# A change to a kernel

A Trainium2 kernel in Tile for eight cores. Each change is traced through the code before it is run; then its result is given, and at the end why.

## The inputs

From the reference program:

~~~python
kernel_name = 'mk_adaln_d2_jaxref_r8_5f5e69'
~~~

The reference program's inputs, by name, type and shape, before any split over the cores:

~~~text
L0_attn_X: bfloat16 [32, 256, 128]
L0_attn_W_q: bfloat16 [128, 128]
L0_attn_W_k: bfloat16 [128, 128]
L0_attn_W_v: bfloat16 [128, 128]
L0_attn_b_q: bfloat16 [128]
L0_attn_b_k: bfloat16 [128]
L0_attn_b_v: bfloat16 [128]
L0_ffn_w_gate: bfloat16 [352, 128]
L0_ffn_w_up: bfloat16 [352, 128]
L0_ffn_w_down: bfloat16 [128, 352]
L0_c: bfloat16 [32, 128]
L0_wmod: bfloat16 [128, 768]
L1_attn_qkv_kernel: bfloat16 [128, 384]
L1_attn_qkv_bias: bfloat16 [1, 384]
L1_ffn_gate_w: bfloat16 [8, 128]
L1_ffn_w1: bfloat16 [8, 128, 704]
L1_ffn_w2: bfloat16 [8, 704, 128]
L1_ffn_w3: bfloat16 [8, 128, 704]
L1_c: bfloat16 [32, 128]
L1_wmod: bfloat16 [128, 768]
~~~

## The kernel

This version passes the check below. Lines that stand in the diff are not repeated here, as marked.

~~~python
import concourse.bass as bass
import concourse.tile as tile
from concourse import mybir
F32 = mybir.dt.float32
F16 = mybir.dt.float16
BF = mybir.dt.bfloat16
I32 = mybir.dt.int32
ALU = mybir.AluOpType
AF = mybir.ActivationFunctionType
AX = mybir.AxisListType
GRID_K = float(0.19 ** 0.5 * 2 ** 11)
GRID_C = float(1.05 * 2 ** 22)
ALL8 = ("core_a", "core_b", "hbm")
def input_shard_spec():
    return {
        "L0_attn_X": (ALL8, None, None),
        "L0_c": (ALL8, None),
        "L1_c": (ALL8, None),
    }
def bc(ap, dim, n):
    shp = list(ap.shape)
    a = ap.unsqueeze(dim)
    shp.insert(dim, n)
    return a.to_broadcast(shp)
def kernel(tc, ins, outs):
    nc = tc.nc
    V, A, G, PE, SP = nc.vector, nc.scalar, nc.gpsimd, nc.tensor, nc.sync
    import contextlib
    es = contextlib.ExitStack()
    with es:
        es.enter_context(nc.allow_low_precision(reason="16-bit operands"))
        es.enter_context(nc.allow_non_contiguous_dma(reason="small strided loads"))
        cst = es.enter_context(tc.tile_pool(name="cst", bufs=1))
# ... lines 34 to 51 stand in the diff
        bq_b = stp.tile([128, 2], BF, name="bq_b")
        for i, k in enumerate(("q", "k")):
            SP.dma_start(out=bq_b[:, i:i + 1], in_=ins["L0_attn_b_" + k][:].rearrange("(d o) -> d o", o=1))
        bv_b = cst.tile([1, 128], BF, name="bv_b")
        SP.dma_start(out=bv_b[:], in_=ins["L0_attn_b_v"][:].rearrange("(o d) -> o d", o=1))
        wgu_b = stp.tile([88, 8, 128], BF, name="wgu_b")
        SP.dma_start(out=wgu_b[:, 0:4, :], in_=ins["L0_ffn_w_gate"][:, :].rearrange("(c p) d -> p c d", p=88))
        SP.dma_start(out=wgu_b[:, 4:8, :], in_=ins["L0_ffn_w_up"][:, :].rearrange("(c p) d -> p c d", p=88))
        wd_b = stp.tile([128, 352], BF, name="wd_b")
        SP.dma_start(out=wd_b[:], in_=ins["L0_ffn_w_down"][:, :])
        SP.dma_start(out=wm_b[:, 1, :], in_=ins["L1_wmod"][:, :])
        wqkv_b = stp.tile([128, 384], BF, name="wqkv_b")
        SP.dma_start(out=wqkv_b[:], in_=ins["L1_attn_qkv_kernel"][:, :])
        b1_b = stp.tile([128, 3], BF, name="b1_b")
        for i in range(3):
            SP.dma_start(out=b1_b[:, i:i + 1], in_=ins["L1_attn_qkv_bias"][:, :].rearrange("o (j t e) -> t j e o", j=16, t=3)[i].flatten_outer_dims() if False else
                         ins["L1_attn_qkv_bias"][:, :].rearrange("o (j t e) -> t j (e o)", j=16, t=3)[i], allow_slow_non_contiguous=True)
        gwT = cst.tile([128, 4], BF, name="gwT")
        SP.dma_start(out=gwT[:], in_=ins["L1_ffn_gate_w"][0:4, :].rearrange("e d -> d e"), allow_slow_non_contiguous=True)
        w1 = cst.tile([128, 4, 704], BF, name="w1")
        w3 = cst.tile([128, 4, 704], BF, name="w3")
        w2 = cst.tile([128, 22, 128], BF, name="w2")
        for e in range(4):
            SP.dma_start(out=w1[:, e, :], in_=ins["L1_ffn_w1"][e])
            SP.dma_start(out=w3[:, e, :], in_=ins["L1_ffn_w3"][e])
        for e in range(4):
            ep, o = divmod(e, 2)
            base = ep * 11 + o * 5
            SP.dma_start(out=w2[:, base:base + 5, :], in_=ins["L1_ffn_w2"][e, 0:640, :].rearrange("(c p) d -> p c d", p=128))
            SP.dma_start(out=w2[64 * o:64 * o + 64, ep * 11 + 10, :], in_=ins["L1_ffn_w2"][e, 640:704, :])
        idf = cst.tile([128, 128], F32, name="idf")
        G.memset(idf[:], 1.0)
        G.affine_select(out=idf[:], in_=idf[:], compare_op=ALU.is_equal, fill=0.0, base=0, pattern=[[-1, 128]], channel_multiplier=1)
        idh = cst.tile([128, 128], F16, name="idh")
        V.tensor_copy(out=idh[:], in_=idf[:])
        idb = cst.tile([128, 128], BF, name="idb")
        V.tensor_copy(out=idb[:], in_=idf[:])
        mkf = stp.tile([128, 64], F32, name="mkf")
        G.iota(mkf[:], pattern=[[1, 16], [16, 4]], base=0, channel_multiplier=0, allow_small_or_imprecise_dtypes=True)
        tpf = stp.tile([128, 1], F32, name="tpf")
        pti = stp.tile([128, 3], I32, name="pti")
        G.iota(pti[:, 0:1], pattern=[[0, 1]], base=0, channel_multiplier=1)
        V.tensor_scalar(out=pti[:, 1:2], in0=pti[:, 0:1], scalar1=3, scalar2=4, op0=ALU.bitwise_and, op1=ALU.logical_shift_left)
        V.tensor_scalar(out=pti[:, 2:3], in0=pti[:, 0:1], scalar1=2, scalar2=15, op0=ALU.logical_shift_right, op1=ALU.bitwise_and)
# ... lines 96 to 142 stand in the diff
        V.tensor_scalar(out=bqf[:, 0:1], in0=bqf[:, 0:1], scalar1=qsc, scalar2=None, op0=ALU.mult)
        w1q = cst.tile([128, 3, 16, 8], BF, name="w1q")
        G.tensor_copy(out=w1q[:], in_=wqkv_b[:].rearrange("p (j t e) -> p t j e", j=16, t=3))
        b1f = cst.tile([128, 3], F32, name="b1f")
# ... lines 147 to 161 stand in the diff
            V.reciprocal(out=iv, in_=sc)
# ... lines 163 to 193 stand in the diff
        X2 = X3 = X1
        OUT = cst.tile([128, 8, 128], BF, name="OUT")
        def ln_stats(src, T):
            st = sm.tile([128, T, 6], F32, tag="st", name="st")
            for t in range(T):
                V.bn_stats(out=st[:, t, :], in_=src[:, t, :])
            mv = sm.tile([128, 6, T], F32, tag="mv", name="mv")
            V.tensor_tensor(out=mv[:, 0, :], in0=st[:, :, 1], in1=st[:, :, 4], op=ALU.subtract)
            V.tensor_tensor(out=mv[:, 1, :], in0=st[:, :, 1], in1=st[:, :, 4], op=ALU.add)
            V.tensor_tensor(out=mv[:, 2, :], in0=st[:, :, 2], in1=st[:, :, 5], op=ALU.add)
            V.tensor_tensor(out=mv[:, 0, :], in0=mv[:, 0, :], in1=mv[:, 0, :], op=ALU.mult)
            V.scalar_tensor_tensor(out=mv[:, 2, :], in0=mv[:, 0, :], scalar=32.0, in1=mv[:, 2, :], op0=ALU.mult, op1=ALU.add)
            V.tensor_scalar(out=mv[:, 2, :], in0=mv[:, 2, :], scalar1=1.0 / 128, scalar2=1e-5, op0=ALU.mult, op1=ALU.add)
# ... lines 207 to 313 stand in the diff
            for t in range(4):
                A.activation(out=xn[:, t, :], in_=src[:, t, :], func=AF.Identity, scale=rstd[:, t:t + 1], bias=nmr[:, t:t + 1])
            pt = bank(P, "ptl", (128, 512), F16)
            for t in range(4):
                PE.transpose(pt[:, t * 128:(t + 1) * 128], xn[:, t, :], idh[:])
            for b in range(2):
                bb = 2 * P + b
                V.tensor_scalar(out=dst[:, b * 256:(b + 1) * 256], in0=pt[:, b * 256:(b + 1) * 256],
                                scalar1=FM[1][:, sl, bb:bb + 1], scalar2=FM[1][:, sh, bb:bb + 1], op0=ALU.mult, op1=ALU.add)
        def l1_attn(P):
            t0 = 4 * P
            hT = wk.tile([128, 512], F16, tag="hTh", name="hTa")
            ln_to_T(X2[:, t0:t0 + 4, :], P, 0, 1, hT)
            qd = wk.tile([128, 3, 512], F16, tag="qd", bufs=1, name="qd")
            for i in range(3):
                pq = bank(P, "pq1")
                PE.matmul(pq[:], lhsT=w1q[:, i, :, :], rhs=hT[:], start=True, stop=True)
                A.activation(out=qd[:, i, :], in_=pq[:], func=AF.Identity, scale=1.0 / 16 if i == 0 else 1.0, bias=b1f[:, i:i + 1])
            dq = dr.tile([3, 128, 512], F16, tag="dq", name="dq")
            SP.dma_start(out=dq[:].rearrange("i p t -> p i t"), in_=qd[:])
            qt = QKVT[P]
            for g in range(4):
# ... lines 336 to 342 stand in the diff
            for q8 in range(4):
                pvt = bank(P, "pvt", (128, 8, 128), F16)
                for u in range(8):
                    hk = q8 * 8 + u
# ... lines 347 to 353 stand in the diff
            for hu in range(2):
                p1s, p2s = [], []
# ... lines 356 to 362 stand in the diff
                    for hl in range(4):
                        hh = hu * 4 + hl
                        s1 = bank(P, "s1")
                        for k in range(4):
                            n = (4 - k) * 64
                            for ab in range(2):
                                g = gp * 2 + ab
                                lw = kr[32 * g:32 * g + 8, 0, hh * 4 + k, :, :].rearrange("e j r -> e (j r)")
                                rv = qt[32 * g:32 * g + 8, 0, :, hh * 16 + 4 * k:hh * 16 + 16].rearrange("e j (c r) -> e c j r", r=4)
                                if k == 2:
                                    o = s2[64 * ab:64 * ab + 64, hl, :]
                                else:
                                    o = s1[64 * ab:64 * ab + 64, offs[k]:offs[k] + n]
                                PE.matmul(o, lhsT=lw, rhs=rv, start=True, stop=True)
                        A.activation(out=p1[:, hl, :], in_=s1[:], func=AF.Exp)
                    A.activation(out=p2[:], in_=s2[:], func=AF.Exp)
                    p1v = p1[:, :, 0:128].rearrange("p h (a s) -> p h a s", a=2)
# ... lines 380 to 386 stand in the diff
                        hl = h2 * 2 + hq
                        hh = hu * 4 + hl
                        for k in range(4):
                            n = (4 - k) * 64
                            for g in range(4):
                                gp, ab = divmod(g, 2)
                                if k == 2:
                                    rv = p2s[gp][64 * ab:64 * ab + 64, hl, :]
                                else:
                                    rv = p1s[gp][64 * ab:64 * ab + 64, hl, offs[k]:offs[k] + n]
                                c0 = ((hh * 4 + k) * 4 + g) * 16
                                PE.matmul(av[32 * g:32 * g + 32, hq, 256 - n:256], lhsT=vp[64 * ab:64 * ab + 64, c0:c0 + 32], rhs=rv, start=(k == 0), stop=(k == 3))
# ... lines 399 to 414 stand in the diff
                V.scalar_tensor_tensor(out=on[:, c], in0=oT[:, 0, c], scalar=FM[1][:, 2, 2 * P + b:2 * P + b + 1], in1=rs[:, c], op0=ALU.mult, op1=ALU.mult)
            pt = bank(P, "ptx")
            for t in range(4):
                PE.transpose(pt[:, t * 128:(t + 1) * 128], on[:, t * 128:(t + 1) * 128], idf[:])
            V.tensor_tensor(out=X3[:, t0:t0 + 4, :], in0=pt[:].rearrange("p (t d) -> p t d", t=4), in1=X2[:, t0:t0 + 4, :], op=ALU.add)
        def l1_moe(P):
            t0 = 4 * P
            hT = wk.tile([128, 512], F16, tag="hTh", name="hTm")
            ln_to_T(X3[:, t0:t0 + 4, :], P, 3, 4, hT)
            pl = bank(P, "pl")
            for t in range(4):
                PE.matmul(pl[:, t * 4:t * 4 + 4], lhsT=hT[:, t * 128:(t + 1) * 128], rhs=gwT[:], start=True, stop=True)
            lg = sm.tile([128, 4, 4], F32, tag="lg", name="lg")
            V.tensor_copy(out=lg[:], in_=pl[:, 0:16].rearrange("p (t e) -> p t e", e=4))
            rk = sm.tile([128, 4, 4], F32, tag="rk", name="rk")
            cm = sm.tile([128, 4, 3], F32, tag="cm", name="cm")
            V.memset(rk[:, :, 0:1], 3.0)
            V.memset(rk[:, :, 1:2], 2.0)
            V.memset(rk[:, :, 2:3], 1.0)
            V.memset(rk[:, :, 3:4], 0.0)
            for d in (1, 2, 3):
                n = 4 - d
                V.tensor_tensor(out=cm[:, :, 0:n], in0=lg[:, :, 0:n], in1=lg[:, :, d:4], op=ALU.is_ge)
                V.tensor_tensor(out=rk[:, :, 0:n], in0=rk[:, :, 0:n], in1=cm[:, :, 0:n], op=ALU.subtract)
                V.tensor_tensor(out=rk[:, :, d:4], in0=rk[:, :, d:4], in1=cm[:, :, 0:n], op=ALU.add)
            mx = sm.tile([128, 4], F32, tag="mx", name="mx")
            ex = sm.tile([128, 4, 4], F32, tag="ex", name="ex")
            V.tensor_scalar(out=rk[:], in0=rk[:], scalar1=1.5, scalar2=0.5, op0=ALU.is_lt, op1=ALU.mult)
            V.tensor_tensor(out=ex[:], in0=rk[:], in1=lg[:], op=ALU.mult)
            V.tensor_reduce(out=mx[:], in_=ex[:], axis=AX.X, op=ALU.add)
# ... lines 445 to 451 stand in the diff
            ht = wk.tile([128, 512], F16, tag="ht", name="ht")
            A.activation(out=ht[:], in_=pth[:], func=AF.Copy)
            xe = wk.tile([128, 4, 4, 128], F16, tag="xe", bufs=1, name="xe")
            for t in range(4):
                dg = wk.tile([128, 4, 128], F16, tag="dg", name="dg")
                for e in range(4):
                    G.tensor_scalar(out=dg[:, e, :], in0=idh[:], scalar1=ex[:, t, e:e + 1], scalar2=0.0, op0=ALU.mult, op1=ALU.add)
# ... lines 459 to 470 stand in the diff
                    e = 2 * ep + cc // 5
                    hc = (cc % 5) * 128
                    PE.matmul(pg[:], lhsT=w1[:, e, hc:hc + 128], rhs=hT[:], start=True, stop=True)
                    PE.matmul(pu[:], lhsT=w3[:, e, hc:hc + 128], rhs=xe[:, e, :, :], start=True, stop=True)
                else:
                    PE.matmul(pg[:], lhsT=wl[:, 0, ep, :], rhs=hT[:], start=True, stop=True)
                    for o in range(2):
                        PE.matmul(pu[64 * o:64 * o + 64, :], lhsT=wl[:, 1, ep, 64 * o:64 * o + 64], rhs=xe[:, 2 * ep + o, :, :], start=True, stop=True)
                sl = wk.tile([128, 512], F16, tag="sl", name="sl", bufs=2)
                A.activation(out=sl[:], in_=pg[:], func=AF.Silu)
# ... lines 481 to 488 stand in the diff
            for t in range(4):
                PE.transpose(pt[:, t * 128:(t + 1) * 128], ys[:, t * 128:(t + 1) * 128], idf[:])
            V.tensor_tensor(out=OUT[:, t0:t0 + 4, :], in0=pt[:].rearrange("p (t d) -> p t d", t=4), in1=X3[:, t0:t0 + 4, :], op=ALU.add)
        def exchange(P):
            with tc.collective(replica_groups=[list(range(8))], shared_outs=[every[P][:]], sems=1) as cc:
                (recv,) = cc.sems
                cc.remote_dma_broadcast_einops(every[P][:].rearrange("p r t d -> p r (t d)"), OUT[:, 4 * P:4 * P + 4, :].rearrange("p t d -> p (t d)"), remote_sem=recv, repeat="R p f -> S p R f")
                cc.wait_inc(recv, 16, acquire=[every[P][:]])
# ... lines 497 to 512 stand in the diff
        for P in range(2):
            q = late.tile([128, 3, 16, 128], F16, name=f"qkvt{P}")
            G.memset(q[:, 1:3, :, :], 0.0)
            QKVT.append(q)
            v = late.tile([128, 32 * 64 + 16], BF, name=f"vp{P}")
# ... lines 518 to 526 stand in the diff
~~~

## The check

Each version is built for the chip and then run in the instruction-level simulator with its race detector on. The run must end, and the outputs must be finite and agree with the reference within bounds. A version can fail by a data race, a semaphore race, a deadlock, NaN or inf, wrong values, a read of memory that it has not written, or a refusal by the build. The simulator fills memory that was never written with NaN and refuses most reads of bytes that still belong to an earlier tile. Tile gives a tile its slot at its first write; tiles of one tag take their slots in the order in which the code first writes them, while other ready work may be reordered; a deadlock over slots is found when the kernel is built.

## Change 1, to the kernel above

~~~diff
--- before.py
+++ after.py
@@ -34,18 +34,20 @@
         wk = es.enter_context(tc.tile_pool(name="wk", bufs=2))
         sm = es.enter_context(tc.tile_pool(name="sm", bufs=4))
         dr = es.enter_context(tc.tile_pool(name="dr", bufs=2, space=bass.MemoryType.DRAM))
-        ps = es.enter_context(tc.tile_pool(name="ps", bufs=4, space=bass.MemoryType.PSUM))
+        ps = es.enter_context(tc.tile_pool(name="ps", bufs=8, space=bass.MemoryType.PSUM))
         stc = contextlib.ExitStack()
         stp = stc.enter_context(tc.tile_pool(name="stp", bufs=1))
         def bank(P, name, shape=(128, 512), dt=F32):
-            return ps.tile(list(shape), dt, tag=f"g{P}", name=name)
+            return ps.tile(list(shape), dt, tag="g", name=name)
         xb = cst.tile([128, 8, 128], BF, name="xb")
-        SP.dma_start(out=xb[:], in_=ins["L0_attn_X"][:, :, :].flatten_outer_dims().rearrange("(t p) d -> p t d", p=128))
+        xv = ins["L0_attn_X"][:, :, :].flatten_outer_dims().rearrange("(t p) d -> p t d", p=128)
         cT = stp.tile([128, 2, 4], BF, name="cT")
+        wm_b = stp.tile([128, 2, 768], BF, name="wm_b")
         SP.dma_start(out=cT[:, 0, :], in_=ins["L0_c"][:, :].rearrange("b d -> d b"), allow_slow_non_contiguous=True)
+        A.dma_start(out=xb[:, 0:2, :], in_=xv[:, 0:2, :])
+        SP.dma_start(out=wm_b[:, 0, :], in_=ins["L0_wmod"][:, :])
         SP.dma_start(out=cT[:, 1, :], in_=ins["L1_c"][:, :].rearrange("b d -> d b"), allow_slow_non_contiguous=True)
-        wm_b = stp.tile([128, 2, 768], BF, name="wm_b")
-        SP.dma_start(out=wm_b[:, 0, :], in_=ins["L0_wmod"][:, :])
+        SP.dma_start(out=xb[:, 2:8, :], in_=xv[:, 2:8, :])
         wq_b = stp.tile([128, 3, 128], BF, name="wq_b")
         for i, k in enumerate(("q", "k", "v")):
             SP.dma_start(out=wq_b[:, i, :], in_=ins["L0_attn_W_" + k][:, :])
@@ -96,47 +98,58 @@
         V.tensor_tensor(out=tpf[:], in0=pti[:, 1:2], in1=pti[:, 2:3], op=ALU.add)
         mk = cst.tile([128, 64], BF, name="mk")
         V.tensor_scalar(out=mk[:], in0=mkf[:], scalar1=tpf[:, 0:1], scalar2=None, op0=ALU.is_ge)
-        oh = stp.tile([4, 4, 128], F32, name="oh")
-        G.memset(oh[:], 1.0)
-        G.affine_select(out=oh[:], in_=oh[:], compare_op=ALU.is_equal, fill=0.0, base=0, pattern=[[-1, 4], [0, 128]], channel_multiplier=1)
+        ohf = stp.tile([12, 3, 4, 128], F32, name="ohf")
+        G.memset(ohf[:], 1.0)
+        G.affine_select(out=ohf[:], in_=ohf[:], compare_op=ALU.is_equal, fill=0.0, base=0, pattern=[[-4, 3], [-1, 4], [0, 128]], channel_multiplier=1)
+        oh = stp.tile([12, 4, 128], BF, name="oh")
+        G.tensor_tensor(out=oh[:], in0=ohf[:, 0], in1=ohf[:, 1], op=ALU.add)
+        G.tensor_tensor(out=oh[:], in0=oh[:], in1=ohf[:, 2], op=ALU.add)
         ones1 = cst.tile([1, 128], BF, name="ones1")
         G.memset(ones1[:], 1.0)
-        sT = stp.tile([128, 2, 4], F32, name="sT")
-        A.activation(out=sT[:], in_=cT[:], func=AF.Tanh, scale=0.5)
-        V.scalar_tensor_tensor(out=sT[:], in0=sT[:], scalar=1.0, in1=cT[:], op0=ALU.add, op1=ALU.mult)
-        V.tensor_scalar(out=sT[:], in0=sT[:], scalar1=0.5, scalar2=None, op0=ALU.mult)
-        wm = stp.tile([128, 2, 768], F32, name="wm")
-        A.activation(out=wm[:, 0, :], in_=wm_b[:, 0, :], func=AF.Copy)
-        G.tensor_copy(out=wm[:, 1, :], in_=wm_b[:, 1, :])
-        FM = []
-        for l in range(2):
+        def split3(src, dst, shape):
+            r = stp.tile(shape, F32, name="r3")
+            V.tensor_copy(out=dst(0), in_=src)
+            V.tensor_tensor(out=r[:], in0=src, in1=dst(0), op=ALU.subtract)
+            V.tensor_copy(out=dst(1), in_=r[:])
+            V.tensor_tensor(out=r[:], in0=r[:], in1=dst(1), op=ALU.subtract)
+            V.tensor_copy(out=dst(2), in_=r[:])
+        FM = [cst.tile([128, 6, 4], F32, name=f"fm{l}") for l in range(2)]
+        def modulation(l):
+            sT = stp.tile([128, 4], F32, name="sT")
+            A.activation(out=sT[:], in_=cT[:, l, :], func=AF.Tanh, scale=0.5)
+            V.scalar_tensor_tensor(out=sT[:], in0=sT[:], scalar=1.0, in1=cT[:, l, :], op0=ALU.add, op1=ALU.mult)
+            V.tensor_scalar(out=sT[:], in0=sT[:], scalar1=0.5, scalar2=None, op0=ALU.mult)
+            s3 = stp.tile([128, 3, 4], BF, name="s3")
+            split3(sT[:], lambda i: s3[:, i, :], [128, 4])
             pf = bank(1, "pf")
             for c in range(6):
-                PE.matmul(pf[:, c * 4:(c + 1) * 4], lhsT=wm[:, l, c * 128:(c + 1) * 128], rhs=sT[:, l, :], start=True, stop=True)
-            fm = cst.tile([128, 6, 4], F32, name=f"fm{l}")
-            V.tensor_copy(out=fm[:], in_=pf[:, 0:24].rearrange("p (c b) -> p c b", b=4))
-            V.tensor_scalar(out=fm[:, 1, :], in0=fm[:, 1, :], scalar1=1.0, scalar2=None, op0=ALU.add)
-            V.tensor_scalar(out=fm[:, 4, :], in0=fm[:, 4, :], scalar1=1.0, scalar2=None, op0=ALU.add)
-            for c in (2, 5):
-                sg = sm.tile([128, 4], F32, tag="sg", name="sg")
-                V.tensor_scalar(out=sg[:], in0=fm[:, c, :], scalar1=0.0, scalar2=2.0, op0=ALU.is_ge, op1=ALU.mult)
-                ab = sm.tile([128, 4], F32, tag="ab", name="ab")
-                V.scalar_tensor_tensor(out=ab[:], in0=fm[:, c, :], scalar=-1.0, in1=fm[:, c, :], op0=ALU.mult, op1=ALU.max)
-                V.tensor_scalar(out=ab[:], in0=ab[:], scalar1=0.25, scalar2=None, op0=ALU.max)
-                V.scalar_tensor_tensor(out=fm[:, c, :], in0=sg[:], scalar=-1.0, in1=ab[:], op0=ALU.add, op1=ALU.mult)
-            FM.append(fm)
-        rowp = bank(1, "rowp")
-        rows = stp.tile([4, 4, 128], F32, name="rows")
-        for i, c in enumerate((2, 3, 4, 5)):
-            PE.transpose(rowp[0:4, i * 128:(i + 1) * 128], FM[0][:, c, :], idf[:])
-        V.tensor_copy(out=rows[:], in_=rowp[0:4, :].rearrange("p (c d) -> p c d", c=4))
+                PE.matmul(pf[:, c * 12:(c + 1) * 12], lhsT=wm_b[:, l, c * 128:(c + 1) * 128], rhs=s3[:], start=True, stop=True)
+            fm = FM[l]
+            V.tensor_reduce(out=fm[:], in_=pf[:, 0:72].rearrange("p (c i b) -> p c b i", i=3, b=4), axis=AX.X, op=ALU.add)
+            f2 = fm[:, 1:5:3, :]
+            V.tensor_scalar(out=f2, in0=f2, scalar1=1.0, scalar2=None, op0=ALU.add)
+            f2 = fm[:, 2:6:3, :]
+            sg = stp.tile([128, 2, 4], F32, name="sg")
+            V.tensor_scalar(out=sg[:], in0=f2, scalar1=0.0, scalar2=2.0, op0=ALU.is_ge, op1=ALU.mult)
+            ab = stp.tile([128, 2, 4], F32, name="ab")
+            V.scalar_tensor_tensor(out=ab[:], in0=f2, scalar=-1.0, in1=f2, op0=ALU.mult, op1=ALU.max)
+            V.tensor_scalar(out=ab[:], in0=ab[:], scalar1=0.25, scalar2=None, op0=ALU.max)
+            V.scalar_tensor_tensor(out=f2, in0=sg[:], scalar=-1.0, in1=ab[:], op0=ALU.add, op1=ALU.mult)
         MB = cst.tile([128, 4, 4, 128], F32, name="MB")
-        for b in range(4):
-            pb = bank(1, "pb")
-            PE.matmul(pb[:], lhsT=oh[:, b, :], rhs=rows[:], start=True, stop=True)
-            A.activation(out=MB[:, :, b, :], in_=pb[:].rearrange("p (c d) -> p c d", c=4), func=AF.Copy)
+        def mod_rows():
+            f3 = stp.tile([128, 4, 3, 4], BF, name="f3")
+            split3(FM[0][:, 2:6, :], lambda i: f3[:, :, i, :], [128, 4, 4])
+            rowp = bank(1, "rowp", (12, 4, 128), BF)
+            rows = stp.tile([12, 4, 128], BF, name="rows")
+            for c in range(4):
+                PE.transpose(rowp[:, c, :], f3[:, c, :, :].rearrange("p i b -> p (i b)"), idb[:])
+            V.tensor_copy(out=rows[:], in_=rowp[:])
+            for b in range(4):
+                pb = bank(1, "pb")
+                PE.matmul(pb[:], lhsT=oh[:, b, :], rhs=rows[:], start=True, stop=True)
+                A.activation(out=MB[:, :, b, :], in_=pb[:].rearrange("p (c d) -> p c d", c=4), func=AF.Copy)
         wqf = cst.tile([128, 3, 128], F32, name="wqf")
-        V.tensor_copy(out=wqf[:], in_=wq_b[:])
+        G.tensor_copy(out=wqf[:], in_=wq_b[:])
         bqf = cst.tile([128, 2], F32, name="bqf")
         V.tensor_copy(out=bqf[:], in_=bq_b[:])
         qsc = float(128 ** -0.5)
@@ -147,15 +160,16 @@
         V.tensor_copy(out=b1f[:], in_=b1_b[:])
         V.tensor_scalar(out=b1f[:, 0:1], in0=b1f[:, 0:1], scalar1=1.0 / 16, scalar2=None, op0=ALU.mult)
         wl = cst.tile([128, 2, 2, 128], BF, name="wl")
-        for ep in range(2):
-            for o in range(2):
-                G.tensor_copy(out=wl[:, 0, ep, 64 * o:64 * o + 64], in_=w1[:, 2 * ep + o, 640:704])
-                G.tensor_copy(out=wl[:, 1, ep, 64 * o:64 * o + 64], in_=w3[:, 2 * ep + o, 640:704])
+        def moe_weights():
+            for ep in range(2):
+                for o in range(2):
+                    G.tensor_copy(out=wl[:, 0, ep, 64 * o:64 * o + 64], in_=w1[:, 2 * ep + o, 640:704])
+                    G.tensor_copy(out=wl[:, 1, ep, 64 * o:64 * o + 64], in_=w3[:, 2 * ep + o, 640:704])
         def quant(src, dst, P, nb, st, bf16_src=False, twice=False, en=None, em=None):
             en, em = en or V, em or V
             n = nb * 16
             s3 = src.rearrange("p (b k) -> p b k", k=16)
-            am = wk.tile([128, 3, 64], F32, tag=f"qam{st}", name="am")[:P]
+            am = wk.tile([128, 3, 64], F32, tag="qam", bufs=3, name="am")[:P]
             sc, iv, am = am[:, 0, 0:nb], am[:, 1, 0:nb], am[:, 2, 0:nb]
             V.tensor_reduce(out=am, in_=s3, axis=AX.X, op=ALU.max, apply_absolute_value=True)
             V.tensor_scalar(out=sc, in0=am, scalar1=1.0 / 6.0, scalar2=2e-12 if twice else 1e-12, op0=ALU.mult, op1=ALU.max)
@@ -163,31 +177,32 @@
             if bf16_src:
                 V.tensor_scalar(out=iv, in0=iv, scalar1=1.0 - 2.0 ** -20, scalar2=None, op0=ALU.mult)
             G.tensor_scalar(out=sc, in0=sc, scalar1=-0.5 if twice else -1.0, scalar2=0.0, op0=ALU.mult, op1=ALU.add)
-            xn = wk.tile([128, 704], F32, tag=f"qxn{st}", bufs=1, name="xn")[:P, 0:n]
+            xn = wk.tile([128, 704], F32, tag="qxn", bufs=2, name="xn")[:P, 0:n]
             en.tensor_tensor(out=xn.rearrange("p (b k) -> p b k", k=16), in0=s3, in1=bc(iv, 2, 16), op=ALU.mult)
-            sq = wk.tile([128, 704], F32, tag=f"qsq{st}", bufs=1, name="sq")[:P, 0:n]
+            sq = wk.tile([128, 704], F32, tag="qsq", bufs=2, name="sq")[:P, 0:n]
             A.activation(out=sq, in_=xn, func=AF.Square, scale=GRID_K)
             V.scalar_tensor_tensor(out=xn, in0=sq, scalar=GRID_C, in1=xn, op0=ALU.add, op1=ALU.add)
-            nq = wk.tile([128, 704], F16, tag=f"qnq{st}", bufs=1, name="nq")[:P, 0:n]
+            nq = wk.tile([128, 704], F16, tag="qnq", bufs=2, name="nq")[:P, 0:n]
             V.scalar_tensor_tensor(out=nq, in0=sq, scalar=GRID_C, in1=xn, op0=ALU.add, op1=ALU.subtract)
             em.tensor_tensor(out=dst.rearrange("p (b k) -> p b k", k=16), in0=nq.rearrange("p (b k) -> p b k", k=16), in1=bc(sc, 2, 16), op=ALU.mult)
-        wguq = stp.tile([88, 8, 128], F32, name="wguq")
-        for h in range(2):
-            quant(wgu_b[:, 4 * h:4 * h + 4, :].rearrange("p c d -> p (c d)"), wguq[:, 4 * h:4 * h + 4, :].rearrange("p c d -> p (c d)"), 88, 32, 1, True, em=G)
-        wdq = stp.tile([128, 32 + 352], F16, name="wdq")
-        quant(wd_b[:], wdq[:, 32:384], 128, 22, 1, True, em=G)
         wgT = cst.tile([128, 704], F32, name="wgT")
-        for h in range(2):
-            pw = bank(1, "pw")
-            for c in range(4):
-                PE.transpose(pw[:, c * 88:(c + 1) * 88], wguq[:, h * 4 + c, :], idf[0:88, 0:88])
-            A.activation(out=wgT[:, h * 352:(h + 1) * 352], in_=pw[:, 0:352], func=AF.Copy)
         wdT = cst.tile([128, 3, 128], F16, name="wdT")
-        pwd = bank(1, "pwd", (128, 3, 128), F16)
-        for c, k0 in enumerate((0, 128, 224)):
-            PE.transpose(pwd[:, c, :], wdq[:, 32 + k0:32 + k0 + 128], idh[:])
-        A.activation(out=wdT[:], in_=pwd[:], func=AF.Copy)
-        G.memset(wdT[0:32, 2, :], 0.0)
+        def ffn_weights():
+            wguq = stp.tile([88, 8, 128], F32, name="wguq")
+            for h in range(2):
+                quant(wgu_b[:, 4 * h:4 * h + 4, :].rearrange("p c d -> p (c d)"), wguq[:, 4 * h:4 * h + 4, :].rearrange("p c d -> p (c d)"), 88, 32, 1, True, em=G)
+            wdq = stp.tile([128, 32 + 352], F16, name="wdq")
+            quant(wd_b[:], wdq[:, 32:384], 128, 22, 1, True, em=G)
+            for h in range(2):
+                pw = bank(1, "pw")
+                for c in range(4):
+                    PE.transpose(pw[:, c * 88:(c + 1) * 88], wguq[:, h * 4 + c, :], idf[0:88, 0:88])
+                A.activation(out=wgT[:, h * 352:(h + 1) * 352], in_=pw[:, 0:352], func=AF.Copy)
+            pwd = bank(1, "pwd", (128, 3, 128), F16)
+            for c, k0 in enumerate((0, 128, 224)):
+                PE.transpose(pwd[:, c, :], wdq[:, 32 + k0:32 + k0 + 128], idh[:])
+            A.activation(out=wdT[:], in_=pwd[:], func=AF.Copy)
+            G.memset(wdT[0:32, 2, :], 0.0)
         mhalf = cst.tile([128, 4], F32, name="mhalf")
         G.memset(mhalf[:], -0.5)
         X1 = cst.tile([128, 8, 128], F32, name="X1")
@@ -207,107 +222,93 @@
             G.tensor_tensor(out=mv[:, 4, :], in0=mv[:, 2, :], in1=mhalf[:, 0:T], op=ALU.pow)
             V.scalar_tensor_tensor(out=mv[:, 5, :], in0=mv[:, 1, :], scalar=-0.5, in1=mv[:, 4, :], op0=ALU.mult, op1=ALU.mult)
             return mv[:, 4, :], mv[:, 5, :]
-        def l0_attn(P):
-            t0 = 4 * P
-            rstd, nmr = ln_stats(xb[:, t0:t0 + 4, :], 4)
-            xn = wk.tile([128, 4, 128], F32, tag=f"f{P}", bufs=7, name="xn0")
-            for t in range(4):
+        def ft(name, shape=(128, 256), dt=F32):
+            return wk.tile(list(shape), dt, tag="f", bufs=24, name=name)
+        def l0_attn(b):
+            t0 = 2 * b
+            rstd, nmr = ln_stats(xb[:, t0:t0 + 2, :], 2)
+            xn = ft("xn0", (128, 2, 128))
+            for t in range(2):
                 A.activation(out=xn[:, t, :], in_=xb[:, t0 + t, :], func=AF.Identity, scale=rstd[:, t:t + 1], bias=nmr[:, t:t + 1])
-            pt = bank(P, "pt")
-            for t in range(4):
+            pt = bank(0, "pt", (128, 256))
+            for t in range(2):
                 PE.transpose(pt[:, t * 128:(t + 1) * 128], xn[:, t, :], idf[:])
-            hT = wk.tile([128, 512], F32, tag=f"f{P}", bufs=7, name="hT0")
-            for b in range(2):
-                V.tensor_scalar(out=hT[:, b * 256:(b + 1) * 256], in0=pt[:, b * 256:(b + 1) * 256],
-                                scalar1=FM[0][:, 1, 2 * P + b:2 * P + b + 1], scalar2=FM[0][:, 0, 2 * P + b:2 * P + b + 1], op0=ALU.mult, op1=ALU.add)
-            yield
+            hT = ft("hT0")
+            V.tensor_scalar(out=hT[:], in0=pt[:], scalar1=FM[0][:, 1, b:b + 1], scalar2=FM[0][:, 0, b:b + 1], op0=ALU.mult, op1=ALU.add)
             qk = []
-            for i in range(2):
-                pq = bank(P, "pq")
-                PE.matmul(pq[:], lhsT=wqf[:, i, :], rhs=hT[:], start=True, stop=True)
-                o = wk.tile([128, 512], F32, tag=f"f{P}", bufs=7, name="qk")
-                A.activation(out=o[:], in_=pq[:], func=AF.Identity, scale=qsc if i == 0 else 1.0, bias=bqf[:, i:i + 1])
+            pq = bank(0, "pq", (128, 2, 256))
+            for i in range(2):
+                PE.matmul(pq[:, i, :], lhsT=wqf[:, i, :], rhs=hT[:], start=True, stop=True)
+                o = ft("qk")
+                A.activation(out=o[:], in_=pq[:, i, :], func=AF.Identity, scale=qsc if i == 0 else 1.0, bias=bqf[:, i:i + 1])
                 qk.append(o)
-            pv = bank(P, "pv")
-            for t in range(4):
-                PE.matmul(pv[:, t * 128:(t + 1) * 128], lhsT=hT[:, t * 128:(t + 1) * 128], rhs=wqf[:, 2, :], start=True, stop=False)
-                PE.matmul(pv[:, t * 128:(t + 1) * 128], lhsT=ones1[:], rhs=bv_b[:], start=False, stop=True)
-            vt = wk.tile([128, 2, 2, 128], F32, tag=f"f{P}", bufs=7, name="vt0")
-            V.tensor_tensor(out=vt[:], in0=pv[:].rearrange("p (b t d) -> p b t d", b=2, t=2), in1=bc(MB[:, 0, 2 * P:2 * P + 2, :], 2, 2), op=ALU.mult)
-            yield
-            for b in range(2):
-                pS = bank(P, "pS")
+            pv = bank(0, "pv", (128, 2, 128))
+            for t in range(2):
+                PE.matmul(pv[:, t, :], lhsT=hT[:, t * 128:(t + 1) * 128], rhs=wqf[:, 2, :], start=True, stop=False)
+                PE.matmul(pv[:, t, :], lhsT=ones1[:], rhs=bv_b[:], start=False, stop=True)
+            vt = ft("vt0", (128, 2, 128))
+            V.tensor_tensor(out=vt[:], in0=pv[:], in1=bc(MB[:, 0, b, :], 1, 2), op=ALU.mult)
+            pS = bank(0, "pS", (128, 2, 256))
+            for i in range(2):
+                PE.matmul(pS[:, i, :], lhsT=qk[0][:, i * 128:(i + 1) * 128], rhs=qk[1][:], start=True, stop=True)
+            nm = sm.tile([128, 2], F32, tag="nm", name="nm")
+            V.tensor_reduce(out=nm[:], in_=pS[:], axis=AX.X, op=ALU.max, negate=True)
+            ss = sm.tile([128, 2], F32, tag="ss", name="ss")
+            pe = [ft("pe") for _ in range(2)]
+            for i in range(2):
+                A.activation(out=pe[i][:], in_=pS[:, i, :], func=AF.Exp, bias=nm[:, i:i + 1], accum_out=ss[:, i:i + 1])
+            V.reciprocal(out=ss[:], in_=ss[:])
+            pT = bank(0, "pT", (128, 2, 256))
+            pts = [ft("pts") for _ in range(2)]
+            for tcb in range(2):
                 for i in range(2):
-                    c0 = b * 256 + i * 128
-                    PE.matmul(pS[:, i * 256:(i + 1) * 256], lhsT=qk[0][:, c0:c0 + 128], rhs=qk[1][:, b * 256:(b + 1) * 256], start=True, stop=True)
-                nm = sm.tile([128, 2], F32, tag="nm", name="nm")
-                V.tensor_reduce(out=nm[:], in_=pS[:].rearrange("p (i t) -> p i t", i=2), axis=AX.X, op=ALU.max, negate=True)
-                ss = sm.tile([128, 2], F32, tag="ss", name="ss")
-                pe = wk.tile([128, 2, 256], F32, tag=f"f{P}", bufs=7, name="pe")
-                for i in range(2):
-                    A.activation(out=pe[:, i, :], in_=pS[:, i * 256:(i + 1) * 256], func=AF.Exp, bias=nm[:, i:i + 1], accum_out=ss[:, i:i + 1])
-                V.reciprocal(out=ss[:], in_=ss[:])
-                yield
-                pT = bank(P, "pT")
+                    PE.transpose(pT[:, tcb, i * 128:(i + 1) * 128], pe[i][:, tcb * 128:(tcb + 1) * 128], idf[:])
+                A.activation(out=pts[tcb][:], in_=pT[:, tcb, :], func=AF.Copy)
+            po = bank(0, "po", (128, 2, 128))
+            for i in range(2):
                 for tcb in range(2):
-                    for i in range(2):
-                        PE.transpose(pT[:, tcb * 256 + i * 128:tcb * 256 + (i + 1) * 128], pe[:, i, tcb * 128:(tcb + 1) * 128], idf[:])
-                pts = wk.tile([128, 2, 256], F32, tag=f"f{P}", bufs=7, name="pts")
-                A.activation(out=pts[:], in_=pT[:].rearrange("p (i t) -> p i t", i=2), func=AF.Copy)
-                po = bank(P, "po")
-                for i in range(2):
-                    for tcb in range(2):
-                        PE.matmul(po[:, i * 128:(i + 1) * 128], lhsT=pts[:, tcb, i * 128:(i + 1) * 128], rhs=vt[:, b, tcb, :], start=(tcb == 0), stop=(tcb == 1))
-                for i in range(2):
-                    tt = t0 + 2 * b + i
-                    V.scalar_tensor_tensor(out=X1[:, tt, :], in0=po[:, i * 128:(i + 1) * 128], scalar=ss[:, i:i + 1], in1=xb[:, tt, :], op0=ALU.mult, op1=ALU.add)
-                yield
-        def l0_ffn(P):
-            t0 = 4 * P
-            rstd, nmr = ln_stats(X1[:, t0:t0 + 4, :], 4)
-            xn = wk.tile([128, 2, 2, 128], F32, tag=f"f{P}", bufs=7, name="xn1")
-            for t in range(4):
-                A.activation(out=xn[:, t // 2, t % 2, :], in_=X1[:, t0 + t, :], func=AF.Identity, scale=rstd[:, t:t + 1], bias=nmr[:, t:t + 1])
-            G.tensor_tensor(out=xn[:], in0=xn[:], in1=bc(MB[:, 2, 2 * P:2 * P + 2, :], 2, 2), op=ALU.mult)
-            G.tensor_tensor(out=xn[:], in0=xn[:], in1=bc(MB[:, 1, 2 * P:2 * P + 2, :], 2, 2), op=ALU.add)
-            hq = wk.tile([128, 512], F32, tag=f"f{P}", bufs=7, name="hq")
-            quant(xn[:].rearrange("p b t d -> p (b t d)"), hq[:], 128, 32, P)
-            pt = bank(P, "pt1")
-            for t in range(4):
+                    PE.matmul(po[:, i, :], lhsT=pts[tcb][:, i * 128:(i + 1) * 128], rhs=vt[:, tcb, :], start=(tcb == 0), stop=(tcb == 1))
+            for i in range(2):
+                V.scalar_tensor_tensor(out=X1[:, t0 + i, :], in0=po[:, i, :], scalar=ss[:, i:i + 1], in1=xb[:, t0 + i, :], op0=ALU.mult, op1=ALU.add)
+        def l0_ffn(b):
+            t0 = 2 * b
+            rstd, nmr = ln_stats(X1[:, t0:t0 + 2, :], 2)
+            xn = ft("xn1", (128, 2, 128))
+            for t in range(2):
+                A.activation(out=xn[:, t, :], in_=X1[:, t0 + t, :], func=AF.Identity, scale=rstd[:, t:t + 1], bias=nmr[:, t:t + 1])
+            G.tensor_tensor(out=xn[:], in0=xn[:], in1=bc(MB[:, 2, b, :], 1, 2), op=ALU.mult)
+            G.tensor_tensor(out=xn[:], in0=xn[:], in1=bc(MB[:, 1, b, :], 1, 2), op=ALU.add)
+            hq = ft("hq")
+            quant(xn[:].rearrange("p t d -> p (t d)"), hq[:], 128, 16, 0, em=G)
+            pt = bank(0, "pt1", (128, 256))
+            for t in range(2):
                 PE.transpose(pt[:, t * 128:(t + 1) * 128], hq[:, t * 128:(t + 1) * 128], idf[:])
-            hT = wk.tile([128, 512], F32, tag=f"f{P}", bufs=7, name="hT1")
+            hT = ft("hT1")
             A.activation(out=hT[:], in_=pt[:], func=AF.Copy)
-            yield
-            for tp in range(2):
-                h2 = wk.tile([128, 2, 352], F32, tag=f"h2{P}", name="h2", bufs=1)
-                for i in range(2):
-                    t = 2 * tp + i
-                    pg = bank(P, "pg")
-                    pu = bank(P, "pu")
-                    PE.matmul(pg[:, 0:352], lhsT=hT[:, t * 128:(t + 1) * 128], rhs=wgT[:, 0:352], start=True, stop=True)
-                    PE.matmul(pu[:, 0:352], lhsT=hT[:, t * 128:(t + 1) * 128], rhs=wgT[:, 352:704], start=True, stop=True)
-                    sg = wk.tile([128, 352], F32, tag="sg", name="sgf")
-                    A.activation(out=sg[:], in_=pg[:, 0:352], func=AF.Tanh, scale=0.5)
-                    V.scalar_tensor_tensor(out=sg[:], in0=sg[:], scalar=1.0, in1=pg[:, 0:352], op0=ALU.add, op1=ALU.mult)
-                    V.tensor_tensor(out=h2[:, i, :], in0=sg[:], in1=pu[:, 0:352], op=ALU.mult)
-                yield
-                h2q = wk.tile([128, 2, 352], F16, tag="h2q", name="h2q")
-                quant(h2[:].rearrange("p i k -> p (i k)"), h2q[:].rearrange("p i k -> p (i k)"), 128, 44, P, twice=True)
-                yield
-                pf = bank(P, "pffn", (128, 256))
-                for i in range(2):
-                    t = 2 * tp + i
-                    ph = bank(P, "ph", (128, 3, 128), F16)
-                    for c, k0 in enumerate((0, 128, 224)):
-                        PE.transpose(ph[:, c, :], h2q[:, i, k0:k0 + 128], idh[:])
-                    hk = wk.tile([128, 3, 128], F16, tag="hk", name="hk")
-                    A.activation(out=hk[:], in_=ph[:], func=AF.Copy)
-                    for c in range(3):
-                        PE.matmul(pf[:, i * 128:(i + 1) * 128], lhsT=hk[:, c, :], rhs=wdT[:, c, :], start=(c == 0), stop=(c == 2))
-                tm = wk.tile([128, 2, 128], F32, tag="tm", name="tm")
-                V.tensor_tensor(out=tm[:], in0=pf[:].rearrange("p (t d) -> p t d", t=2), in1=bc(MB[:, 3, 2 * P + tp, :], 1, 2), op=ALU.mult)
-                G.tensor_tensor(out=X2[:, t0 + 2 * tp:t0 + 2 * tp + 2, :], in0=tm[:], in1=X1[:, t0 + 2 * tp:t0 + 2 * tp + 2, :], op=ALU.add)
-                yield
+            h2 = wk.tile([128, 2, 352], F32, tag="h2", name="h2")
+            for t in range(2):
+                pg = bank(0, "pg")
+                pu = bank(0, "pu")
+                PE.matmul(pg[:, 0:352], lhsT=hT[:, t * 128:(t + 1) * 128], rhs=wgT[:, 0:352], start=True, stop=True)
+                PE.matmul(pu[:, 0:352], lhsT=hT[:, t * 128:(t + 1) * 128], rhs=wgT[:, 352:704], start=True, stop=True)
+                sg = wk.tile([128, 352], F32, tag="sg", name="sgf")
+                A.activation(out=sg[:], in_=pg[:, 0:352], func=AF.Tanh, scale=0.5)
+                V.scalar_tensor_tensor(out=sg[:], in0=sg[:], scalar=1.0, in1=pg[:, 0:352], op0=ALU.add, op1=ALU.mult)
+                V.tensor_tensor(out=h2[:, t, :], in0=sg[:], in1=pu[:, 0:352], op=ALU.mult)
+            h2q = wk.tile([128, 2, 352], F16, tag="h2q", name="h2q")
+            quant(h2[:].rearrange("p i k -> p (i k)"), h2q[:].rearrange("p i k -> p (i k)"), 128, 44, 0, twice=True, em=G)
+            pf = bank(0, "pffn", (128, 256))
+            for i in range(2):
+                ph = bank(0, "ph", (128, 3, 128), F16)
+                for c, k0 in enumerate((0, 128, 224)):
+                    PE.transpose(ph[:, c, :], h2q[:, i, k0:k0 + 128], idh[:])
+                hk = wk.tile([128, 3, 128], F16, tag="hk", name="hk")
+                A.activation(out=hk[:], in_=ph[:], func=AF.Copy)
+                for c in range(3):
+                    PE.matmul(pf[:, i * 128:(i + 1) * 128], lhsT=hk[:, c, :], rhs=wdT[:, c, :], start=(c == 0), stop=(c == 2))
+            tm = ft("tm", (128, 2, 128))
+            V.tensor_tensor(out=tm[:], in0=pf[:].rearrange("p (t d) -> p t d", t=2), in1=bc(MB[:, 3, b, :], 1, 2), op=ALU.mult)
+            G.tensor_tensor(out=X2[:, t0:t0 + 2, :], in0=tm[:], in1=X1[:, t0:t0 + 2, :], op=ALU.add)
         def ln_to_T(src, P, sh, sl, dst):
             rstd, nmr = ln_stats(src, 4)
             xn = wk.tile([128, 4, 128], F16, tag="xnh", name="xnh")
@@ -336,7 +337,6 @@
                 SP.dma_start(out=qt[32 * g:32 * g + 8, :, :, :].rearrange("e i j t -> e (i j) t"),
                              in_=dq[:].rearrange("i (j e) t -> e (i j) t", e=8)[:, :, g * 128:(g + 1) * 128])
             vp = VP[P]
-            yield
             kr = wk.tile([128, 2, 32, 16, 4], F16, tag="kr", name="kr", bufs=2)
             for i in range(2):
                 G.tensor_copy(out=kr[:, i, :, :, :], in_=qt[:, 1 + i, :, :].rearrange("p j (k r) -> p k j r", r=4))
@@ -347,7 +347,6 @@
                     for a in range(2):
                         PE.transpose(pvt[64 * a:64 * a + 64, u, :], kr[:, 1, hk, :, :].rearrange("p j r -> p (j r)"), idh[:])
                 V.tensor_copy(out=vp[:, 0:2048].rearrange("p (u g e) -> p u g e", g=4, e=16)[:, q8 * 8:(q8 + 1) * 8, :, 0:8], in_=pvt[:].rearrange("p u (g e) -> p u g e", g=4)[:, :, :, 0:8])
-            yield
             os_ = wk.tile([128, 16, 128], BF, tag="os", bufs=1, name="os")
             mk4 = bc(mk[:], 1, 4)
             offs = {3: 0, 0: 64, 1: 320}
@@ -356,7 +355,6 @@
                 for gp in range(2):
                     p1 = wk.tile([128, 4, 512], BF, tag="p1", name="p1")
                     p2 = wk.tile([128, 4, 128], BF, tag="p2", name="p2")
-                    yield
                     p1s.append(p1)
                     p2s.append(p2)
                     s2 = bank(P, "s2", (128, 4, 128))
@@ -380,7 +378,6 @@
                     V.tensor_tensor(out=p1v, in0=p1v, in1=bc(mk4, 2, 2), op=ALU.mult)
                     V.tensor_tensor(out=p1[:, :, 320:384], in0=p1[:, :, 320:384], in1=mk4, op=ALU.mult)
                     V.tensor_tensor(out=p2[:, :, 0:64], in0=p2[:, :, 0:64], in1=mk4, op=ALU.mult)
-                yield
                 for h2 in range(2):
                     av = bank(P, "av", (128, 2, 256))
                     for hq in range(2):
@@ -399,16 +396,14 @@
                     hb = (hu * 4 + h2 * 2) * 16
                     V.tensor_copy(out=os_[:, :, hb:hb + 32].rearrange("p j (c r) -> p c j r", r=4),
                                   in_=av[:].rearrange("p h (c j r) -> p (h c) j r", c=4, r=4))
-            yield
             do = dr.tile([16, 16, 4, 128], BF, tag="do", name="do")
             for g in range(4):
                 SP.dma_start(out=do[:, :, g, :].rearrange("j o t -> o j t"), in_=os_[32 * g:32 * g + 16, :, :])
             oT = wk.tile([128, 2, 512], BF, tag="oT", name="oT")
             for i in range(2):
                 SP.dma_start(out=oT[:, i, :], in_=do[:, 8 * i:8 * i + 8, :, :].rearrange("j e g t -> j e (g t)"))
-            yield
-            on = wk.tile([128, 512], F32, tag=f"f{P}", bufs=7, name="on")
-            rs = wk.tile([128, 512], F32, tag=f"f{P}", bufs=7, name="rs")
+            on = wk.tile([128, 512], F32, tag="f2", bufs=3, name="on")
+            rs = wk.tile([128, 512], F32, tag="f2", bufs=3, name="rs")
             V.reciprocal(out=rs[:], in_=oT[:, 1, :])
             for b in range(2):
                 c = slice(b * 256, (b + 1) * 256)
@@ -445,7 +440,6 @@
             V.tensor_tensor(out=ex[:], in0=lg[:], in1=bc(mx[:], 2, 4), op=ALU.subtract)
             A.activation(out=ex[:], in_=ex[:], func=AF.Tanh)
             V.scalar_tensor_tensor(out=ex[:], in0=ex[:], scalar=1.0, in1=rk[:], op0=ALU.add, op1=ALU.mult)
-            yield
             pth = bank(P, "pth", (128, 512), F16)
             for t in range(4):
                 PE.transpose(pth[:, t * 128:(t + 1) * 128], hT[:, t * 128:(t + 1) * 128], idh[:])
@@ -459,12 +453,9 @@
                 px = bank(P, "px")
                 PE.matmul(px[:], lhsT=ht[:, t * 128:(t + 1) * 128], rhs=dg[:], start=True, stop=True)
                 V.tensor_copy(out=xe[:, :, t, :], in_=px[:].rearrange("p (e k) -> p e k", e=4))
-            yield
             py = bank(P, "py")
             for c in range(22):
                 ep, cc = divmod(c, 11)
-                if c % 4 == 3:
-                    yield
                 pg = bank(P, "pgm")
                 pu = bank(P, "pum")
                 if cc < 10:
@@ -481,8 +472,7 @@
                 hm = wk.tile([128, 512], F16, tag="hm", name="hm", bufs=3)
                 V.tensor_tensor(out=hm[:], in0=sl[:], in1=pu[:], op=ALU.mult)
                 PE.matmul(py[:], lhsT=w2[:, c, :], rhs=hm[:], start=(c == 0), stop=(c == 21))
-            yield
-            ys = wk.tile([128, 512], F32, tag=f"f{P}", bufs=7, name="ys")
+            ys = wk.tile([128, 512], F32, tag="f2", bufs=3, name="ys")
             for b in range(2):
                 A.activation(out=ys[:, b * 256:(b + 1) * 256], in_=py[:, b * 256:(b + 1) * 256], func=AF.Copy, scale=FM[1][:, 5, 2 * P + b:2 * P + b + 1])
             pt = bank(P, "pty")
@@ -497,16 +487,16 @@
             ov = outs[0][:, :, :].flatten_outer_dims().rearrange("(r q t p) d -> q p r t d", r=8, q=2, t=4)[P]
             for r in range(8):
                 SP.dma_start(out=ov[:, r], in_=every[P][:, r])
-        def run(*gens):
-            gens = list(gens)
-            while gens:
-                for g in list(gens):
-                    try:
-                        next(g)
-                    except StopIteration:
-                        gens.remove(g)
-        run(l0_attn(0))
-        run(l0_ffn(0), l0_attn(1))
+        modulation(0)
+        l0_attn(0)
+        mod_rows()
+        l0_attn(1)
+        ffn_weights()
+        modulation(1)
+        l0_ffn(0)
+        l0_attn(2)
+        l0_ffn(1)
+        l0_attn(3)
         stc.close()
         late = es.enter_context(tc.tile_pool(name="late", bufs=1, reuse_waits="tile"))
         QKVT, VP = [], []
@@ -518,9 +508,12 @@
             G.memset(v[:], 1.0)
             VP.append(v)
         every = [late.tile([128, 8, 4, 128], BF, name=f"every{P}") for P in range(2)]
-        run(l1_attn(0), l0_ffn(1))
-        run(l1_attn(1))
-        run(l1_moe(0))
+        l1_attn(0)
+        l0_ffn(2)
+        l0_ffn(3)
+        moe_weights()
+        l1_attn(1)
+        l1_moe(0)
         exchange(0)
-        run(l1_moe(1))
+        l1_moe(1)
         exchange(1)
~~~

### Trace

1. The diff, in order.
 - PSUM pool `ps` goes from 4 to 8 buffers under a single tag `"g"`. Loads of `xb`, `cT` and `wm_b` are reordered, with `xb` split between the A and SP queues.
 - `oh` becomes a 12-row BF selector built from `ohf`. Modulation becomes functions `modulation(l)` and `mod_rows()` with a three-part BF split. `wqf` moves to G.
 - `moe_weights()` and `ffn_weights()` become functions. The `quant` tags are merged.
 - `l0_attn(b)` and `l0_ffn(b)` work per batch (2 row tiles) with tag `"f"`, 24 buffers.
 - Yields leave `l1_attn` and `l1_moe`. `on`, `rs` and `ys` use `"f2"`, 3 buffers.
 - The driver becomes straight calls, and `stc.close()` falls between `l0_attn(3)` and the late pool.

2. PSUM space. Eight buffers of one bank are 8 × 2 KiB = 16 KiB per partition, the whole PSUM that the Trainium skill's PSUM page gives. Before, two tags of 4 made the same 8 banks. The largest tile is (128, 512) F32 = 2048 bytes; `pvt` at (128, 8, 128) F16 is also 2048. Closed.

3. Can slots run out? In `l1_moe`, `py` stays live for 22 trips while `pg` and `pu` rotate. Trip 0 first writes pg, pu, py; seven slots remain for the pairs. `pg` and `pu` are read by A and V, then free. In `l1_attn` one group holds `s2` plus four `s1` in turn. In `l0_attn(b)` the tiles are pt, pq, pv, pS, pT, po, each read soon after writing. No cycle arises.

4. Loads. `xv[:, 0:2, :]` goes through A into `xb[:, 0:2, :]`, and `xv[:, 2:8, :]` through SP into the other six tiles. Together they cover t = 0..7. `wm_b` is now declared before its first DMA, and half 1 is still loaded by the later unchanged line. Closed.

5. SBUF. `"f"` is 24 × 1 KiB = 24 KiB and `"f2"` 3 × 2 KiB = 6 KiB, against 2 × 7 × 2 KiB = 28 KiB plus `tm` at 2 KiB. `qam` falls from 4 to 3 buffers; `qxn`, `qsq`, `qnq` and `h2` keep two in all. In `stp`, `ohf` adds 6144 bytes and `wm` removes 6144. Growth is nil or negative.

6. The selector. The affine value is p − 4j − b, so `ohf[p, j, b, :]` is 1 where p = 4j + b. Summing j = 0, 1, 2 gives `oh[p, b, :]` = 1 for p mod 4 = b: p = 0, 4, 8 for b = 0 and p = 3, 7, 11 for b = 3. All 12 rows are filled by the memset first. The operands are SBUF on G, which is allowed. Closed.

7. `modulation(l)`. Each c writes `pf[:, c*12:(c+1)*12]`, so c = 5 ends at column 72. The matmul takes `s3[:]`, 3 × 4 = 12 columns ordered (i, b). The reduce view `"p (c i b) -> p c b i"` sums i and yields [128, 6, 4], the shape of `fm`. `1:5:3` picks 1 and 4; `2:6:3` picks 2 and 5, as the old lines did. Each group has a single matmul, so repeated `start=True` in one bank clears bits nobody needs later. Is `s3` complete? `split3` writes dst(0), dst(1) and dst(2). Closed.

8. `mod_rows()` by itself. `f3[:, c]` is [128, 12] with column i*4 + b. Its transpose writes `rowp[:, c, :]`, [12, 128] BF with BF input and `idb`; rows are 256 bytes, aligned pairs. `rows` copies it. The matmul with `oh[:, b, :]` adds the three parts of batch b into [128, 512], and A writes `MB[:, :, b, :]`. For b = 0..3 all of MB is covered. The arithmetic fits.

9. Who writes `MB`, and when? The declaration `MB = cst.tile([128, 4, 4, 128], F32, name="MB")` writes nothing. The only writer is inside `mod_rows()`: `A.activation(out=MB[:, :, b, :], ...)`. Formerly those writes stood at top level, ahead of every reader. Now the order is the driver's:
 `modulation(0)`, `l0_attn(0)`, `mod_rows()`, `l0_attn(1)`, ...

10. Does `l0_attn(0)` read MB? Its body has `V.tensor_tensor(out=vt[:], in0=pv[:], in1=bc(MB[:, 0, b, :], 1, 2), op=ALU.mult)`. With b = 0 this reads `MB[:, 0, 0, :]`, 128 F32 values per partition. `l0_attn` is a plain function with no `yield`, so the call issues the whole body, this line included, before `mod_rows()` starts. Could scheduling move the write forward? Dependencies follow program order: the read comes first, so the later A write is a write after that read and must wait for it. Nothing in the lines preceding the read fills `MB`. It is a `cst` tile with one buffer, without any memset in the printed lines.

11. Consequence. At that instruction the slot of `MB` has had no first write; its bytes are unwritten, NaN in the simulator. Were it not caught there, `vt` would carry NaN into `po` and `X1[:, 0:2, :]`. Later readers, `l0_attn(1)` onward and `l0_ffn(0)` with `MB[:, 1..3]`, come after `mod_rows()` and are ordered behind its writes.

12. Other uses by function order. `FM[0]` is written by `modulation(0)` ahead of `l0_attn(0)`. `wgT` and `wdT` come from `ffn_weights()` ahead of `l0_ffn(0)`. `FM[1]` is written by `modulation(1)` before `l1_attn(0)`. `wl` is filled by `moe_weights()` before `l1_moe(0)`. `X2` for P = 0 needs batches 0 and 1, both done before `l1_attn(0)`; batches 2 and 3 come from `l0_ffn(2)` and `l0_ffn(3)` before `l1_attn(1)`. After `stc.close()` no `stp` name is used. Only `MB` is out of order.

13. `"f"` slots: one `l0_attn(b)` uses xn, hT, two qk, vt, two pe, two pts = 9 tiles; 24 buffers hold them and each is released by its last reader. No hang is apparent.

14. Weighing: the read of `MB` ahead of its sole writer is fixed by call order and so occurs on every schedule. The expected failure is a read of never-written memory at the `vt` multiply in the first attention batch; NaN in an output would only be the later symptom of the same fault.

Verdict before the run: it reads memory that it has not written, or goes out of bounds (chance of passing: 3 in 100).

### Result

The version read memory that it had not written, or went out of bounds.

~~~text
concourse.bass_interp.WorkerFailure: Worker process crashed during simulation: 1 (exit code 1), 2 (exit code 1), 3 (exit code 1), 4 (exit code 1), 5 (exit code 1), 6 (exit code 1), 7 (exit code 1), 8 (exit code 1)
Worker 1 raised RuntimeError: Attempt to read data for sbuf tensor MB_188 (id: 32) accessed memory that's uninitialized
(The other workers' errors are in this exception's `raised`, and on stderr.)
~~~

## Trying a fix

Steps 9 to 11 found it: `MB_188` in Worker 1's message is `MB`, read uninitialized by the `vt` multiply of `l0_attn(0)`. The repair must place `mod_rows()` between `modulation(0)`, which fills `FM[0]`, and that call. Later readers already follow it.

~~~diff
--- before.py
+++ after.py
@@ -489,6 +489,6 @@
                 SP.dma_start(out=ov[:, r], in_=every[P][:, r])
         modulation(0)
+        mod_rows()
         l0_attn(0)
-        mod_rows()
         l0_attn(1)
         ffn_weights()
~~~

With the swap, four activations fill every batch of `MB` before the first multiply reads it, and `FM[0]` is complete before `mod_rows()`. No tile is added, so SBUF and PSUM totals stay put. The `rowp` and `pb` tiles are drained at once and hold none of the eight banks long. The risk left is a second fault that the early stop hid, in the batch-wise code, the three-part split or the merged tags; none shows in the printed lines. Chance of passing: 87 in 100.

The patched version passed the check.

The patched version passes, so the run confirms that the missing order was the fault and that no second one that this check can see was hidden behind it; it was not run on a chip. The swap cures the fault. "The repair must place `mod_rows()`" before the whole call is too strict: the code needs its writes only before the `vt` multiply. The patch gives up the change's placing of `l0_attn(0)` ahead of the `MB` rows.

## Why change 1 failed

Tile orders accesses as the code writes them, so a read traced ahead of the only writer gets no wait for it. The code's call order and the message show that this happened here. Before the change the `MB` loop stood at top level ahead of `run(l0_attn(0))`, which protected the multiply. A chip would be harmed too: it would use whatever SBUF bytes lay there, giving wrong values for batch 0 (not run).

The trace in hindsight. The forecast was right, by the right cause. Steps 9 and 10 decided it, and both hold.

Step 2's sizes hold: the (128, 512) F32 tile and `pvt` are each 2048 bytes. Step 3's "Trip 0 first writes pg, pu, py; seven slots remain for the pairs" holds too, with 8 − 1 = 7.

Slots and space (steps 3, 5 and 13) are settled when the kernel is built: change 1 already reached the simulator, and the patch adds no tile and passed too. Step 11's spread of NaN into `X1` was not seen in a run.

To carry over. When top-level setup code is moved into a function, list the readers of each tile it fills and check that the call stands before the first traced read of every one, inside called bodies too.
